# A change to a kernel

A Trainium2 kernel in raw Bass. Each change is traced through the code before it is run; then its result is given, and at the end why.

## The inputs

From the reference program:

~~~python
kernel_name = 'mk_sandwich_d2_jaxref_r8_ec12b3'
~~~

The reference program's inputs, by name, type and shape:

~~~text
L0_attn_x: float32 [4, 512, 256]
L0_attn_rms_w: float32 [256]
L0_attn_wq: float32 [256, 256]
L0_attn_bq: float32 [256]
L0_attn_wk: float32 [256, 256]
L0_attn_bk: float32 [256]
L0_attn_wv: float32 [256, 256]
L0_attn_bv: float32 [256]
L0_attn_wo: float32 [256, 256]
L0_attn_bo: float32 [256]
L0_ffn_Wg: float32 [256, 8]
L0_ffn_w1: float32 [8, 256, 1024]
L0_ffn_w2: float32 [8, 1024, 256]
L1_attn_W_qkv: float32 [768, 256]
L1_attn_W_proj: float32 [256, 256]
L1_ffn_gate_w: float32 [8, 256]
L1_ffn_w_gate: float32 [8, 128, 256]
L1_ffn_w_up: float32 [8, 128, 256]
L1_ffn_w_down: float32 [8, 256, 128]
L1_ffn_sh_gate: float32 [256, 256]
L1_ffn_sh_up: float32 [256, 256]
L1_ffn_sh_down: float32 [256, 256]
L1_ffn_se_gate_w: float32 [1, 256]
~~~

## The kernel

This version passes the check below. Parts that the changes do not touch are left out, as marked.

~~~python
from contextlib import ExitStack
import numpy as np
import concourse.bass as bass
from concourse import mybir
F32 = mybir.dt.float32
BF16 = mybir.dt.bfloat16
F32R = mybir.dt.float32r
I32 = mybir.dt.int32
U32 = mybir.dt.uint32
ALU = mybir.AluOpType
ACT = mybir.ActivationFunctionType
AX_X = mybir.AxisListType.X
P = 128
BATCH, SEQ, D = 4, 512, 256
HEADS, HD = 16, 16
# ... lines 16 to 20 left out
GROUPS = 4
HPG = HEADS // GROUPS
# ... lines 23 to 32 left out
HB = E1 + 2
# ... lines 34 to 36 left out
def held(eng, gate, on, value):
    eng.wait_ge(on, value)
    eng.sem_inc(gate, 1)
class Joining:
    def __init__(self, nc, ctx, keep, tag, then_stats=True, shift=None):
        self.nc, self.keep, self.then_stats, self.shift = nc, keep, then_stats, shift
        sb = lambda n, shape: ctx.enter_context(nc.sbuf_tensor(f"{tag}_{n}", shape, F32))
        sem = lambda n: ctx.enter_context(nc.semaphore(f"{tag}_{n}"))
# ... lines 45 to 125 left out
STACKS = 3
# ... lines 127 to 129 left out
def stack_buffers(sb, rope):
    q_tiles = HPG * (32 if rope else 64) // P
    return {"q_st": [sb(f"q_st{i}", [P, q_tiles, SEQ], F32R) for i in range(STACKS)],
            "k_st": [sb(f"k_st{i}", [P, HPG, SEQ], F32R) for i in range(STACKS)],
            "v": sb("v", [P, 2, TPB, HEADS, VW]), "nm": sb("nm", [P, q_tiles, TPB, P], F32R)}
def need(eng, sem, count):
    if count > 0:
        eng.wait_ge(sem, count)
def max_work(k):
# ... lines 139 to 144 left out
    return [(h, 0, h * P) for h in range(HPG)]
# ... lines 146 to 172 left out
        T = (b - 1) * GROUPS
# ... lines 174 to 187 left out
        T = (b + 1) * GROUPS
# ... lines 189 to 213 left out
    order = first + sorted(start, key=lambda name: start[name]) + final
    fills_at, done_at = {}, {}
    for name in sorted(start, key=lambda name: start[name]):
        T, at = start[name]
# ... lines 218 to 221 left out
def attention_phase(nc, keep, w, layer, route, w1=None, w2=None, early=None, stacks=None, wide=None):
    wide = wide or []
    rope = layer == 0
    scale = 2 * float(HD) ** -0.5 if rope else float(D) ** -0.5
    DIMS = HD // 2 if rope else HD
    SLOT = 32 if rope else 64
    Q_TILES = HPG * SLOT // P
    PER_TILE = HPG // Q_TILES
    ROWS = slice(2, 2 + 3 * DIMS)
    TILE_HEADS = P // DIMS
    PT = 2 * HEADS // TILE_HEADS
# ... lines 233 to 235 left out
    SHARED = TILE_HEADS // HPG
    FILL, FIRST, FINAL, FILLS_AT, DONE_AT = misc_plan(rope, Q_TILES)
    held_sems = []
    with ExitStack() as ctx:
        def sb(name, shape, dt=F32):
            return ctx.enter_context(nc.sbuf_tensor(f"a{layer}_{name}", shape, dt))
        def psum(name, shape, dt=F32):
            return ctx.enter_context(nc.psum_tensor(f"a{layer}_{name}", shape, dt))
        def sem(name):
            held_sems.append(nc.alloc_semaphore(name=f"a{layer}_{name}"))
            return held_sems[-1]
        if not rope:
            w_qk = sb("w_qk", [P, KC, 4, P])
            w_v, w_o = sb("w_v", [P, KC, D]), sb("w_o", [P, KC, D])
        identr = sb("identr", [P, P], F32R)
        if rope:
            w_qk, w_v, w_o, w_g, rms_w = early["qk"], early["v"], early["o"], early["g"], early["rms_w"]
            bias, bias_v, bias_o, rot = early["bias"], early["bias_v"], early["bias_o"], (early["rot1"], early["rot2"])
            part = [sb("part_q", [P, 2, SEQ]), sb("part_k", [P, 2, SEQ])]
            resid = [sb(f"resid{i}", [P, TPB, D]) for i in range(2)]
            w_gc, ones_f = sb("w_gc", [P, KC, E0]), sb("ones_f", [P, P])
        y_t = sb("y_t", [P, KC, SEQ])
        hi, lo = [[sb(f"{n}{i}", [P, SEQ], F32R) for i in range(2)] for n in ("hi", "lo")]
        stacks = stacks or stack_buffers(sb, rope)
        q_st, k_st, v, nm = stacks["q_st"], stacks["k_st"], stacks["v"], stacks["nm"]
        q_less = sb("q_less", [P, Q_TILES, SEQ], F32R)
        probs = sb("probs", [P, PROBS, SEQ])
        nmax = sb("nmax", [P, 2, TPB, HPG])
        pv_sb = sb("pv_sb", [P, SEQ])
        mask_f, masked_s = sb("mask_f", [P, SEQ]), [sb(f"masked_s{i}", [P, SEQ]) for i in range(2)]
        rsum = sb("rsum", [P, TPB, HPG])
        o_t = sb("o_t", [P, KC, SEQ])
        stats, moments = sb("stats", [P, TPB, 6]), sb("moments", [P, 2, TPB, 2])
        var_eps, inv = sb("var_eps", [P, 2, TPB]), sb("inv", [P, TPB])
        ps_a = [psum(f"ps_a{i}", [P, SEQ]) for i in range(A_BANKS)]
        ps_b = [psum(f"ps_b{i}", [P, SEQ]) for i in range(B_BANKS)]
        ps_pv = psum("ps_pv", [P, SEQ])
        ps_m = [psum(f"ps_m{i}", [P, SEQ]) for i in range(M_BANKS)]
        weights_in, cleared_rows, ones_in = sem("weights_in"), sem("cleared_rows"), sem("ones_in")
        mask_wide = sem("mask_wide")
        v_zeroed, v_ready, identr_ready = sem("v_zeroed"), sem("v_ready"), sem("identr_ready")
        y_first, y_ready = sem("y_first"), sem("y_ready")
        m_full, m_free = [[sem(f"{n}{i}") for i in range(M_BANKS)] for n in ("m_full", "m_free")]
        rotated, turned, hi_done, pieces = sem("rotated"), sem("turned"), sem("hi_done"), sem("pieces")
# ... lines 280 to 285 stand in the diff
        sub_stats, x_stats, sub_moments, x_moments = sem("sub_stats"), sem("x_stats"), sem("sub_moments"), sem("x_moments")
        sub_var, x_var, sub_root, x_root = sem("sub_var"), sem("x_var"), sem("sub_root"), sem("x_root")
        normed, joined = sem("normed"), sem("joined")
        scaled_rows, resid_ready, gate_ones = sem("scaled_rows"), sem("resid_ready"), sem("gate_ones")
        shift = keep["shift"][:, 0 if rope else 1, :]
        wide_in, wide_hi, wide_lo = sem("wide_in"), sem("wide_hi"), sem("wide_lo")
        q_zeroed = sem("q_zeroed")
        gates, get_at = route["gates"], route["get_at"]
        if rope:
            n_stats, n_moments = sb("n_stats", [P, TILES, 6]), sb("n_moments", [P, TILES, 2])
            base_root = sem("base_root")
            n_var, n_rms = sb("n_var", [P, TILES]), sb("n_rms", [P, TILES])
            ry_t = sb("ry_t", [P, KC, SEQ])
            logits, ex_in, expd = sb("logits", [P, TILES, E0]), sb("ex_in", [P, TILES, E0 + 2]), sb("expd", [P, TILES, E0 + 2])
            top, top_at, top_atf = sb("top", [P, TILES, 8]), sb("top_at", [P, TILES, 8], U32), sb("top_atf", [P, TILES, 2])
            total, inv_total = sb("total", [P, TILES]), sb("inv_total", [P, TILES])
            numbers = sb("numbers", [P, E0])
            hot, hot_sum = sb("hot", [P, 2, TILES, E0]), sb("hot_sum", [P, TILES, E0], BF16)
            prior = sb("prior", [P, TILES + 1, E0], BF16)
            before, ones = sb("before", [P, P], BF16), sb("ones", [P, P], BF16)
            picked, rank, fits = sb("picked", [P, 2, TILES, E0]), sb("rank", [P, 2, TILES]), sb("fits", [P, 2, TILES])
            slot, far, put_at = sb("slot", [P, 2, TILES]), sb("far", [P, 2, TILES]), sb("put_at", [P, 2, TILES], U32)
            n_chain, n_var_ready, n_root = [[sem(f"{n}{i}") for i in range(2)] for n in ("n_chain", "n_var_ready", "n_root")]
            N_TILES = (slice(TPB, 2 * TPB), slice(2 * TPB, TILES))
            first_in, first_hi, first_lo, second_in = sem("first_in"), sem("first_hi"), sem("first_lo"), sem("second_in")
            route_consts, ry_ready, chain = sem("route_consts"), sem("ry_ready"), sem("chain")
            to_exp, exp_done, hot_ready = sem("to_exp"), sem("exp_done"), sem("hot_ready")
            slots_ready, scattered = sem("slots_ready"), sem("scattered")
        else:
            rows2 = [sb(f"rows2_{i}", [P, 2, D]) for i in range(DEEP)]
            c_stats, c_moments = sb("c_stats", [P, TPB, 6]), sb("c_moments", [P, 2, TPB, 2])
            c_var, c_inv = sb("c_var", [P, 2, TPB]), sb("c_inv", [P, TPB])
            gathered = [sem(f"gathered{i}") for i in range(DEEP)]
            scaled_done, summed, c_joined = sem("scaled_done"), sem("summed"), sem("c_joined")
            c_stats_done, c_moments_done, c_var_ready, c_root = [
                [sem(f"{n}{i}") for i in range(2)] for n in ("c_stats_done", "c_moments_done", "c_var_ready", "c_root")]
        SHARE = wide[0][1].shape[-1] // BATCH if wide else 1
        wide_raw = [sb(f"wide_raw{n}", [P, KC, SHARE]) for n in range(len(wide))]
        scratch = w["scratch"]
        def wide_cols(a, b):
            return a[:, :, b * SHARE:(b + 1) * SHARE]
        def bank(name):
            return ps_m[FILL[name][0]]
        def filled(eng, name):
            eng.wait_ge(m_full[FILL[name][0]], FILL[name][1] + 1)
        def emptied(eng, name):
            eng.wait_ge(m_free[FILL[name][0]], FILL[name][1] + 1)
        def free(name):
            return m_free[FILL[name][0]]
        def tile(a, n):
# ... lines 336 to 341 stand in the diff
            if not rope:
                for dst, src in ((w_qk[:, :, :, :], w["qk"]), (w_v[:, :, :], w["v"]), (w_o[:, :, :], w["o"])):
                    sp.dma_start(dst, src).then_inc(weights_in, 16)
            def load_wide(b):
                if b > 0:
                    sp.wait_ge(wide_lo, b * len(wide))
                for n, (src, _, _) in enumerate(wide):
                    sp.dma_start(wide_raw[n][:, :, :], wide_cols(src, b)).then_inc(wide_in, 16)
            def store_pieces(b, at):
                j = ORDER[at]
                sp.wait_ge(hi_done, b * PT + (at + 1))
                rows = slice(0, 2) if j < PT // 2 else slice(0, 3, 2)
                rest = 2 if j < PT // 2 else 1
                sp.dma_start(scratch[b % 2, j, rows].rearrange("r p s -> p r s"),
                             hi[at % 2][:, :].bitcast(F32).unsqueeze(1).to_broadcast([P, 2, SEQ]))\
# ... lines 357 to 362 stand in the diff
                    sp.wait_ge(b_full, (t - STACKS + 1) * PROBS)
                elif not rope or t > 0:
                    if not rope or t == 2:
                        sp.wait_ge(q_zeroed, 1 if rope else t + 1)
                    sp.wait_ge(ones_in, t * HPG if rope else (t + 1) * HPG)
                for which in range(2):
                    if g % SHARED == 0:
                        sp.wait_ge(pieces_out[which], 16 * b * PT + 32 * (g // SHARED + 1))
                    for h in range(HPG):
                        tile_no, at = divmod(g * HPG + h, TILE_HEADS)
                        base = h % PER_TILE * SLOT
                        rows = slice(base + ROWS.start, base + ROWS.stop)
                        dst = (q_st[t % STACKS][rows, h // PER_TILE, :], k_st[t % STACKS][rows, h, :])[which]
                        src = scratch[b % 2, which * (PT // 2) + tile_no].rearrange("r (d h) s -> r d h s", h=TILE_HEADS)
                        sp.dma_start(dst.bitcast(F32), src[:, :, at, :].rearrange("r d s -> (r d) s"))\
                          .then_inc(first_keys[h] if t == 0 and which == 1 else stacked[t % STACKS], 16)
            def clear_slots(first, last):
                for m in range(first, last):
                    e, at = divmod(m, 2)
                    slots = w["dispatched"][e * CAP:(e + 1) * CAP, :].rearrange("(p t) d -> p t d", t=CT)
                    a, n = at * CLEAR, min(CLEAR, CT - at * CLEAR)
                    sp.dma_start(slots[:, a:a + n, :], sub[:, TILES - CLEAR:TILES - CLEAR + n, :])\
# ... lines 385 to 393 stand in the diff
                load_stacks(t)
            for T in range(STEPS):
                b, g = divmod(T, GROUPS)
                if STACKS <= T + 1 < STEPS:
                    load_stacks(T + 1)
                if rope and T < 6:
                    clear_slots(3 * T, 3 * T + 3)
                if rope and T == 9:
                    sp.dma_start(w1["raw"][:, :, :], w["w1"][0].rearrange("(c p) f -> p c f", p=P)).then_inc(first_in, 16)
                if rope and T == 12:
                    sp.dma_start(w2["raw"][:, :, :], w["w2"][0].rearrange("(c p) d -> p c d", p=P)).then_inc(second_in, 16)
                if g in (1, 2) and b + 1 < BATCH:
                    for at in range(PT):
                        if (at == PT - 1) == (g == 2):
                            store_pieces(b + 1, at)
                if wide and g == 3 and b + 1 < BATCH:
                    load_wide(b + 1)
            if rope:
                sp.wait_ge(second_in, 16)
                sp.wait_ge(scattered, 16 * 2 * TILES)
                sp.dma_start(w1["rows"][:, :, :], w["dispatched"][0:CAP, :].rearrange("(p t) d -> p t d", t=CT))\
                  .then_inc(keep["first_rows"], 16)
        @block.gpsimd
        def _(pool):
            def normalise(b, i):
                n = b * TPB + i
                if i == 0 and rope:
                    pool.wait_ge(n_chain[min(b, 2) - 1], 3)
                    pool.wait_ge(n_root[min(b, 2) - 1], 1)
                elif i == 0:
                    pool.wait_ge(c_root[1], b + 1)
                if b == BATCH - 1 and i == 0 and rope:
                    pool.wait_ge(keep["cleared"], 16 * (E0 + 1) * -(-CT // CLEAR))
                nc.gpsimd.tensor_scalar(tile(sub, n), tile(x, n), mean[:, n:n + 1],
                                        (rin if rope else rstd)[:, n:n + 1], ALU.subtract, ALU.mult).then_inc(y_ready, 1)
            def causal(t, n):
                pool.wait_ge(exps, t * PROBS + (4, 8, 8, 10)[n])
                blocks = (probs[:, 0:4, 0:P], probs[:, 4:8, 0:P], probs[:, 4:8, 3 * P:SEQ],
                          probs[:, 8:10, :].rearrange("p k (h n) -> p (k h) n", h=2)[:, :, 0:P])[n]
                nc.gpsimd.affine_select(out=blocks, in_=blocks, compare_op=ALU.is_ge, fill=0.0, base=0,
                                        pattern=[[0, HPG], [1, P]], channel_multiplier=-1).then_inc(masked, 1)
# ... lines 435 to 438 left out
            def lower(b, which):
                pool.wait_ge(hi_done, b * 2 + which + 1)
                nc.gpsimd.tensor_tensor(lo[which][:, :], part[which][:, 0, :], hi[which][:, :].bitcast(F32),
                                        ALU.subtract).then_inc(pieces, 1)
# ... lines 443 to 460 left out
            def route_tables():
                nc.gpsimd.iota(numbers[:, :], [[1, E0]], base=0, channel_multiplier=0,
# ... lines 463 to 467 left out
                nc.gpsimd.affine_select(out=before[:, :], in_=before[:, :], compare_op=ALU.is_gt, fill=0.0, base=0,
# ... lines 469 to 475 left out
            def first_lower(n):
                pool.wait_ge(first_hi, n + 1)
                cols = (slice(None), n // 2, slice(n % 2 * SEQ, (n % 2 + 1) * SEQ))
                nc.gpsimd.tensor_tensor(w1["lo"][cols], w1["raw"][cols], w1["hi"][cols].bitcast(F32),
# ... lines 480 to 555 left out
                        first_lower(2 * (T - 11) + (s > 3))
                    if rope and T in (15, 16) and s in (3, 8):
                        scatter(2 * (T - 15) + s // 8)
                    if rope and b + 1 < BATCH:
                        if g == 1 and s == 6:
                            turn(b + 1, 0)
                        if g == 1 and s == 10:
                            lower(b + 1, 0)
                        if g == 2 and s == 3:
                            turn(b + 1, 1)
                        if g == 2 and s == 5:
                            lower(b + 1, 1)
                    if wide and g == 2 and s in (4, 6) and b < BATCH:
                        n = s // 2 - 2
                        pool.wait_ge(wide_hi, b * len(wide) + n + 1)
                        nc.gpsimd.tensor_tensor(wide_cols(wide[n][2], b), wide_raw[n][:, :, :],
                                                wide_cols(wide[n][1], b).bitcast(F32), ALU.subtract).then_inc(wide_lo, 1)
            if rope:
                for n in range(4, 10):
                    scatter(n)
                root(0, BATCH - 1)
                scatter(10)
                root(1, BATCH - 1)
                scatter(11)
                for n in range(12, TILES):
                    scatter(n)
                pool.wait_ge(scattered, 16 * 2 * TILES)
        @block.scalar
        def _(act):
            def y_evac(b, c):
                name = ("yt", b, c)
                filled(act, name)
                if rope:
                    nc.scalar.mul(y_t[:, c, :], bank(name)[:, :], rms_w[:, c:c + 1]).then_inc(free(name), 1)
                else:
                    nc.scalar.copy(y_t[:, c, :], bank(name)[:, :]).then_inc(free(name), 1)
            def buffer_free(b, j):
                need(act, pieces_out[j % 2], 32 * (b * PT // 2 + j // 2))
# ... lines 594 to 599 stand in the diff
                filled(act, name)
                buffer_free(b, at)
                nc.scalar.copy(hi[at % 2][:, :], bank(name)[:, :]).then_inc(hi_done, 1)
            def v_evac(b, i):
                name = ("v", b, i)
                filled(act, name)
                if b < 2 and i == 0:
                    act.wait_ge(v_ready, 1)
                nc.scalar.copy(v[:, b % 2, 2 * i:2 * i + 2, :, 0:HD],
                               bank(name)[:, :].rearrange("p (i h d) -> p i h d", i=2, d=HD)).then_inc(free(name), 1)
            def less_evac(t, n):
                name = ("nm", t, n)
                filled(act, name)
                nc.scalar.copy(q_less[:, n, :], bank(name)[:, :]).then_inc(free(name), 1)
            def o_evac(b, c):
                name = ("ot", b, c)
                filled(act, name)
                if rope:
                    nc.scalar.activation(o_t[:, c, :], bank(name)[:, :], ACT.Identity,
                                         bias=bias_v[:, c:c + 1]).then_inc(free(name), 1)
                else:
                    nc.scalar.copy(o_t[:, c, :], bank(name)[:, :]).then_inc(free(name), 1)
            def out_evac(b, half):
                name = ("out", b, half)
                filled(act, name)
                n = b * TPB + 2 * half
                nc.scalar.copy(sub[:, n:n + 2, :], bank(name)[:, :].rearrange("p (i d) -> p i d", i=2))\
                    .then_inc(free(name), 1)
            def route_evac(b, c):
                name = ("rt", b, c)
                filled(act, name)
                if b > 0:
                    filled(act, ("lg", b - 1, 0))
                nc.scalar.copy(ry_t[:, c, :], bank(name)[:, :]).then_inc(free(name), 1)
            def scaled(b, i):
                n = b * TPB + i
                if b == 0 and i == 0:
                    act.wait_ge(base_root, 1)
                elif i == 0:
# ... lines 639 to 653 left out
            def evac(name):
# ... lines 655 to 657 left out
                elif kind == "rt":
                    route_evac(b, n)
                elif kind == "pr" and not rope:
                    upper_evac(b, n)
                elif kind == "v":
                    v_evac(b, n)
                elif kind == "ot":
                    o_evac(b, n)
                elif kind == "out" and not rope:
                    out_evac(b, n)
            def level(which, like):
                shape = list(like.shape)
                source = keep["level"][:, which:which + 1]
                for _ in shape[2:]:
                    source = source.unsqueeze(1)
                return source.to_broadcast(shape)
            def clear_stack(i, count):
                nc.scalar.copy(k_st[i][:, :, :], level(0, k_st[i][:, :, :])).then_inc(cleared_rows, 1)
                nc.scalar.copy(q_st[i][:, :, :], level(0, q_st[i][:, :, :])).then_inc(q_zeroed, 1)
                act.wait_ge(cleared_rows, count)
                put_ones(i)
            def put_ones(i):
                for h in range(HPG):
                    base = h % PER_TILE * SLOT
                    rows = k_st[i][base:base + SLOT, h, :]
                    nc.scalar.copy(rows, keep["level"][base:base + SLOT, 1:2].to_broadcast([SLOT, SEQ])).then_inc(ones_in, 1)
            def clear_values(count):
                for b in range(2):
                    for i in range(TPB):
                        nc.scalar.copy(v[:, b, i, :, HD:VW], level(0, v[:, b, i, :, HD:VW])).then_inc(v_zeroed, 1)
                act.wait_ge(v_zeroed, count)
                for b in range(2):
                    last = nc.scalar.copy(v[:, b, :, :, HD:HD + 1].rearrange("p i h c -> p i (h c)"),
                                          level(1, v[:, b, :, :, HD:HD + 1].rearrange("p i h c -> p i (h c)")))
                last.then_inc(v_ready, 1)
            if not rope:
                clear_stack(0, 1)
                nc.scalar.copy(nm[:, :, :, :], level(0, nm[:, :, :, :])).then_inc(v_zeroed, 1)
                clear_values(2 * TPB + 1)
                for i in range(1, STACKS):
                    clear_stack(i, i + 1)
            if rope:
                act.wait_ge(keep["early_in"]["rms_w"], 16)
            for c in range(KC):
                y_evac(0, c)
            if rope:
                put_ones(1)
                clear_stack(2, 1)
# ... lines 706 to 711 stand in the diff
            for i in range(2):
                v_evac(0, i)
            if not rope:
                for j in ORDER[2:4]:
                    upper_evac(0, j)
            else:
                act.wait_ge(keep["early_in"]["bias_v"], 16)
            for T in range(STEPS + 2):
                b, g = divmod(T, GROUPS)
                for s in range(MAXES):
                    for name in DONE_AT.get((T, s), ()):
                        if name[0] == "nm":
                            less_evac(T - 1, name[2])
                    if prob_at(T, s):
                        t, k = prob_at(T, s)
                        act.wait_ge(b_full, t * PROBS + k + 1)
                        if k in (0, 4, 8):
                            need(act, pv_done, (t - 1) * 3 + (k // 4 + 1))
                        nc.scalar.activation(probs[:, k, :], ps_b[k % B_BANKS][:, :], ACT.Exp,
                                             scale=scale).then_inc(exps, 1)
                    for name in DONE_AT.get((T, s), ()):
                        if name[0] not in ("nm", "otr"):
                            evac(name)
                    if s == 6 and 0 <= T - 2 < STEPS:
                        act.wait_ge(pv_done, (T - 2) * 3 + 3)
                        if T - 3 >= 0:
                            filled(act, ("otr", T - 3, 0))
                        nc.scalar.copy(pv_sb[:, :], ps_pv[:, :]).then_inc(pv_copied, 1)
                    if not rope and T < 8 and g == 1 and s in (4, 6, 8, 10):
                        combine_scale((b + 2) * TPB + s // 2 - 2)
                    if rope and (T, s) in ((13, 9), (14, 9)):
                        route_exp(T - 13)
                    if rope and g == 0 and b < BATCH and s in (1, 3, 6, 8):
                        scaled(b, (1, 3, 6, 8).index(s))
                    if rope and (T, s) in ((10, 5), (10, 8), (11, 5), (11, 9)):
                        n = 2 * (T - 10) + s // 8
                        cols = (slice(None), n // 2, slice(n % 2 * SEQ, (n % 2 + 1) * SEQ))
                        act.wait_ge(first_in, 16)
                        nc.scalar.copy(w1["hi"][cols], w1["raw"][cols]).then_inc(first_hi, 1)
                    if rope and b + 1 < BATCH:
                        if g == 1 and s == 8:
                            upper(b + 1, 0)
                        if g == 2 and s == 4:
                            upper(b + 1, 1)
                    if wide and g == 1 and s in (3, 6) and b < BATCH:
                        n = s // 3 - 1
                        act.wait_ge(wide_in, 32 * (b + 1))
                        nc.scalar.copy(wide_cols(wide[n][1], b), wide_raw[n][:, :, :]).then_inc(wide_hi, 1)
            for c in range(KC):
                o_evac(BATCH - 1, c)
            if rope:
                route_exp(2)
                for c in range(KC):
                    route_evac(BATCH - 1, c)
                route_exp(BATCH - 1)
            else:
                for half in range(2):
                    out_evac(BATCH - 1, half)
        @block.tensor
        def _(pe):
            def mask(ps, at):
                return nc.tensor.matmul(ps[:, at:at + P], identb[:, :], mask_q[:, :], start=False, stop=True,
                                        skip_group_check=True)
            def max_unit(t, k):
                n = t * MAXES + k
                ps = ps_a[n % A_BANKS]
# ... lines 778 to 784 stand in the diff
                                            skip_group_check=True)
                    if k == 10:
                        last = mask(ps, at + i * P)
                last.then_inc(a_full, 1)
            def prob_unit(t, k):
                n = t * PROBS + k
                ps = ps_b[n % B_BANKS]
                need(pe, exps, n - B_BANKS + 1)
                if k == 0 or (k == 2 and Q_TILES == 2):
                    emptied(pe, ("nm", t, k // 2))
                for h, j, at in prob_work(k):
                    wd = SEQ - j * P
                    last = nc.tensor.matmul(ps[:, at:at + wd], k_st[t % STACKS][:, h, j * P:(j + 1) * P],
                                            q_less[:, h // PER_TILE, j * P:SEQ], start=True, stop=True,
                                            skip_group_check=True)
                last.then_inc(b_full, 1)
            def less(t, n):
                name = ("nm", t, n)
                need(pe, free(name), FILL[name][1])
                if n == 0:
                    pe.wait_ge(nm_ready, t + 1)
                ps = bank(name)
                for i in range(TPB):
                    nc.tensor.matmul(ps[:, i * P:(i + 1) * P], nm[:, n, i, :], identr[:, :], start=(i == 0), stop=False,
                                     skip_group_check=True)
                nc.tensor.matmul(ps[:, :], identr[:, :], q_st[t % STACKS][:, n, :], start=False, stop=True,
                                 skip_group_check=True).then_inc(m_full[FILL[name][0]], 1)
            def pv(t, j):
                b, g = divmod(t, GROUPS)
                for h in range(HPG):
                    at = j * P
                    rhs = {0: probs[:, h, :], 1: probs[:, 4 + h, 0:3 * P], 3: probs[:, 4 + h, 3 * P:SEQ],
                           2: probs[:, 8 + h // 2, (h % 2) * 2 * P:(h % 2) * 2 * P + 2 * P]}[j]
                    last = nc.tensor.matmul(ps_pv[h * VW:(h + 1) * VW, at:SEQ], v[:, b % 2, j, g * HPG + h, :], rhs,
                                            start=(j == 0), stop=(j == 2), skip_group_check=True)
                return last
            def o_transposes(t):
                name = ("otr", t, 0)
# ... lines 823 to 827 left out
            def fill(name, half):
# ... lines 829 to 834 left out
                elif kind == "otr":
                    o_transposes(b)
                elif kind == "lg":
# ... lines 838 to 847 left out
                elif kind == "gc":
# ... lines 849 to 852 left out
                elif kind == "rk":
# ... lines 854 to 859 left out
                elif kind in ("yt", "ot", "rt"):
                    if kind == "rt":
                        pe.wait_ge(joined, b * TPB + 1)
                    elif kind == "yt":
# ... lines 864 to 874 left out
                elif kind == "pr":
# ... lines 876 to 901 left out
                if not rope and t + 2 < STEPS:
                    max_unit(t + 2, 2)
                pe.wait_ge(masked, t * 4 + 3)
                pv(t, 1)
                pv(t, 3).then_inc(pv_done, 1)
            if not rope:
                pe.wait_ge(weights_in, 16 * 3)
            def fill_whole(name):
                for part in range(PARTS.get(name[0], 1)):
                    fill(name, part)
            if rope:
                turn_identity(nc, ps_b[1], ident, 4)
            else:
                pe.wait_ge(c_root[0], 1)
                turn_identity(nc, ps_b[1], ident, 22)
            for i in range(TPB):
                pe.wait_ge(y_first, i + 1)
                for c in range(KC):
                    last = nc.tensor.transpose(bank(("yt", 0, c))[:, i * P:(i + 1) * P], sub[:, i, c * P:(c + 1) * P],
                                               ident[:, :])
                    if i == TPB - 1:
                        last.then_inc(m_full[FILL["yt", 0, c][0]], 1)
            if rope:
                turn_identity(nc, ps_b[1], ident, 6)
            for name in FIRST[KC:]:
                if rope and name in (("pr", 0, 0), ("v", 0, 0)):
                    pe.wait_ge(keep["early_in"]["qk" if name[0] == "pr" else "v"], 16)
                fill_whole(name)
            if rope:
                for n in ("o", "g"):
                    pe.wait_ge(keep["early_in"][n], 16)
            pe.wait_ge(identr_ready, 1)
            turn_identity(nc, ps_b[1], ident, 30 if rope else 14)
            for T in range(STEPS + 2):
                for s in range(MAXES):
                    if T < STEPS:
                        if s == 0:
                            if not rope and T < STACKS:
# ... lines 940 to 946 stand in the diff
                            turn_identity(nc, ps_b[1], ident, 12)
                    if prob_at(T, s):
                        prob_unit(*prob_at(T, s))
                    if not rope and s == 1:
                        if 0 <= T - 2 < STEPS:
                            values_of_old(T - 2)
                        elif T < STEPS:
                            max_unit(T, 2)
                    for name, half in FILLS_AT.get((T, s), ()):
                        fill(name, half)
                    if rope and s == 2 and 0 <= T - 2 < STEPS:
                        values_of_old(T - 2)
                    if s == 5 and 0 <= T - 2 < STEPS:
                        pe.wait_ge(masked, (T - 2) * 4 + 4)
                        pv(T - 2, 2).then_inc(pv_done, 1)
            for name in FINAL:
                if name == ("rt", BATCH - 1, 0):
                    turn_identity(nc, ps_b[1], ident, 36)
                elif rope and name in (("ot", BATCH - 1, 0), ("out", BATCH - 1, 0)):
                    pe.wait_ge(exps, STEPS * PROBS)
                    turn_identity(nc, ps_b[1], ident, 6)
                fill_whole(name)
            if rope:
                turn_identity(nc, ps_b[1], ident, 143)
        @block.vector
        def _(dve):
            def first_rows():
                for i in range(TPB):
                    nc.vector.tensor_scalar(tile(sub, i), tile(x, i), mean[:, i:i + 1], (rin if rope else rstd)[:, i:i + 1],
                                            ALU.subtract, ALU.mult).then_inc(y_first, 1)
            def small_constants():
                nc.vector.tensor_copy(identr[:, :], ident[:, :]).then_inc(identr_ready, 1)
                nc.vector.memset(mask_f[:, 0:SEQ - P], 0.0).then_inc(mask_wide, 1)
                nc.vector.tensor_copy(mask_f[:, SEQ - P:SEQ], mask_q[:, :]).then_inc(mask_wide, 1)
                dve.wait_ge(mask_wide, 2)
            def rotate(b, j):
                name = ("pr", b, j)
                filled(dve, name)
                if j % 2 == 0:
                    need(dve, pieces, (b - 1) * 2 + j // 2 + 1)
# ... lines 987 to 994 left out
            def lower_first():
                dve.wait_ge(hi_done, 2)
                dve.wait_ge(pieces, 1)
                nc.vector.tensor_tensor(lo[1][:, :], part[1][:, 0, :], hi[1][:, :].bitcast(F32),
                                        ALU.subtract).then_inc(pieces, 1)
            def lower_evac(b, j):
                name, at = ("pr", b, j), ORDER.index(j)
                dve.wait_ge(hi_done, b * PT + at + 1)
                nc.vector.tensor_tensor(lo[at % 2][:, :], bank(name)[:, :], hi[at % 2][:, :].bitcast(F32),
                                        ALU.subtract).then_inc(free(name), 1)
                dve.wait_ge(free(name), FILL[name][1] + 1)
                dve.sem_inc(pieces, 1)
# ... lines 1007 to 1011 left out
            def unit_max(t, k):
# ... lines 1013 to 1031 left out
                nc.vector.tensor_reduce(nmax[:, t % 2, 0, :], ps[:, :].rearrange("p (h n) -> p h n", h=HPG), AX_X, ALU.max,
                                        negate=True).then_inc(a_free, 1)
            def split_max(t):
# ... lines 1035 to 1037 left out
                cols = nm[:, :, :, :].rearrange("p q i (h c) -> p q i h c", c=SLOT)
# ... lines 1039 to 1046 left out
            def o_norm(t):
# ... lines 1048 to 1050 left out
                ps = bank(name)[:, :].rearrange("p (i h c) -> p i h c", h=HPG, c=VW)
                nc.vector.reciprocal(rsum[:, :, :], ps[:, :, :, HD]).then_inc(rsum_ready, 1)
                dve.wait_ge(rsum_ready, t + 1)
                nc.vector.tensor_tensor(
                    sub[:, b * TPB:(b + 1) * TPB, g * HPG * HD:(g + 1) * HPG * HD].rearrange("p i (h d) -> p i h d", d=HD),
                    ps[:, :, :, 0:HD],
                    rsum[:, :, :].unsqueeze(3).to_broadcast([P, TPB, HPG, HD]), ALU.mult).then_inc(free(name), 1)
# ... lines 1058 to 1209 left out
            def evac(name):
# ... lines 1211 to 1213 left out
                elif kind == "out" and rope:
                    out_evac(b, n)
                elif kind == "otr":
                    o_norm(b)
                elif kind == "lg":
                    choose_top(b)
                elif kind == "rk":
                    place(b)
                elif kind == "gc":
# ... lines 1223 to 1356 left out
def setup_phase(nc, keep, x_in, early, stacks, w):
    x, ident, identb = keep["x"], keep["ident"], keep["identb"]
    with ExitStack() as ctx:
        filled, built = ctx.enter_context(nc.semaphore("filled")), ctx.enter_context(nc.semaphore("built"))
        rows_zeroed = ctx.enter_context(nc.semaphore("rows_zeroed"))
        ones_put, pads_zeroed = ctx.enter_context(nc.semaphore("ones_put")), ctx.enter_context(nc.semaphore("pads_zeroed"))
        q_st, k_st, nm = stacks["q_st"], stacks["k_st"], stacks["nm"]
# ... lines 1364 to 1374 left out
        def _(act):
# ... lines 1376 to 1379 left out
            for h in range(HPG):
                rows = slice(h * 32, h * 32 + 32)
                nc.scalar.copy(k_st[0][rows, h, :], keep["level"][rows, 1:2].to_broadcast([32, SEQ])).then_inc(ones_put, 1)
        @block.vector
        def _(dve):
            nc.vector.memset(k_st[0][:, :, :].bitcast(F32), 0.0).then_inc(rows_zeroed, 1)
            nc.vector.memset(nm[:, :, :, :].bitcast(F32), 0.0).then_inc(pads_zeroed, 1)
            nc.vector.memset(q_st[0][:, :, :].bitcast(F32), 0.0).then_inc(pads_zeroed, 1)
        @block.gpsimd
        def _(pool):
# ... lines 1390 to 1395 left out
            for m in (ident, identb):
                nc.gpsimd.affine_select(out=m[:, :], in_=m[:, :], compare_op=ALU.not_equal, fill=1.0, base=0,
                                        pattern=[[-1, P]], channel_multiplier=1).then_inc(built, 1)
            nc.gpsimd.affine_select(out=keep["mask_q"][:, :], in_=keep["mask_q"][:, :], compare_op=ALU.is_ge, fill=NEG,
                                    base=0, pattern=[[-1, P]], channel_multiplier=1).then_inc(built, 1)
            nc.gpsimd.memset(keep["sub"][:, TILES - CLEAR:TILES, :], 0.0).then_inc(built, 1)
def norm_phase(nc, keep, stacks, x_in, early, w):
    x, mean, rstd, rin = keep["x"], keep["mean"], keep["rstd"], keep["rin"]
    lo, hi = 0, TPB
    with ExitStack() as ctx:
        def sb(n, shape, dt=F32):
            return ctx.enter_context(nc.sbuf_tensor(f"norm_{n}", shape, dt))
        def sem(n):
            return ctx.enter_context(nc.semaphore(f"norm_{n}"))
# ... lines 1410 to 1434 left out
        def _(act):
            q, k = stacks["q_st"][1], stacks["k_st"][1]
            nc.scalar.copy(k[:, :, :], keep["level"][:, 0:1].unsqueeze(1).to_broadcast([P, HPG, SEQ])).then_inc(stack_zeroed, 1)
# ... lines 1438 to 1440 left out
        def _(pool):
            pool.wait_ge(var_ready, 1)
            nc.gpsimd.tensor_tensor(rin[:, lo:hi], var_rms[:, :], minus_half[:, :].to_broadcast([P, TPB]),
                                    ALU.pow).then_inc(root_ready, 1)
        @block.vector
        def _(dve):
# ... lines 1447 to 1451 left out
            for n in range(TPB):
                if n % TPB == 0:
                    dve.wait_ge(keep["x_loaded"][n // TPB], 16)
                last = nc.vector.bn_stats(stats[:, n, :], x[:, lo + n, :])
# ... lines 1456 to 1461 left out
            nc.vector.tensor_scalar(rstd[:, lo:hi], moments[:, :, 1], EPS, None, ALU.add).then_inc(var_ready, 1)
            after(nc.vector.tensor_copy(mean[:, lo:hi], moments[:, :, 0]))
# ... lines 1464 to 1483 left out
def expert_phase(nc, keep, w, w1, w2):
# ... lines 1485 to 1490 left out
    with ExitStack() as ctx:
        def sb(n, shape, dt=F32):
            return ctx.enter_context(nc.sbuf_tensor(f"exp_{n}", shape, dt))
        def sem(n):
            return ctx.enter_context(nc.semaphore(f"exp_{n}"))
# ... lines 1496 to 1498 left out
        x_t = [sb(f"x_t_{n}", [P, KC * CAP], F32R) for n in ("hi", "lo")]
        h = [sb(f"h_{n}", [P, FC, CAP], F32R) for n in ("hi", "lo")]
# ... lines 1501 to 1561 left out
        def _(pool):
            pool.sem_inc(w1_ready, 1)
            def lower(of, hi_ready, count, ready):
                held(pool, gate, hi_ready, count)
                nc.gpsimd.tensor_tensor(of["lo"][:, :, :], of["raw"][:, :, :], of["hi"][:, :, :].bitcast(F32),
# ... lines 1567 to 1572 left out
        def _(act):
            def t_upper(it, p, n):
                src, dst = t_block(n)
                act.wait_ge(t_full, fills(it, p, T_FILLS, n + 1))
                nc.scalar.copy(x_t[0][:, dst], ps_t[(p * T_FILLS + n) % T_BANKS][:, src]).then_inc(t_hi, 1)
            def upper(of, loaded, count, ready):
                act.wait_ge(loaded, count)
                nc.scalar.copy(of["hi"][:, :, :], of["raw"][:, :, :]).then_inc(ready, 1)
# ... lines 1581 to 1596 left out
        def _(dve):
# ... lines 1598 to 1600 left out
            def t_lower(it, p, n):
                src, dst = t_block(n)
                dve.wait_ge(t_hi, fills(it, p, T_FILLS, n + 1))
                nc.vector.tensor_tensor(x_t[1][:, dst], ps_t[(p * T_FILLS + n) % T_BANKS][:, src],
                                        x_t[0][:, dst].bitcast(F32), ALU.subtract).then_inc(t_free, 1)
# ... lines 1606 to 1628 left out
        def _(pe):
# ... lines 1630 to 1637 left out
            def hidden(it, p):
                for f in range(FC):
                    for half in range(2):
                        pe.wait_ge(u_free, fills(it, p, U_FILLS, 2 * f + half + 1))
                        for c in range(KC):
                            for n, (i, j) in enumerate(PASSES):
                                last = nc.tensor.matmul(ps_u[(2 * f + half) % U_BANKS][:, 0:HALF],
                                                        (w1["hi"], w1["lo"])[i][:, c, f * P:(f + 1) * P],
# ... lines 1646 to 1649 left out
            def outputs(it, p, t):
# ... lines 1651 to 1655 left out
                for f in range(FC):
# ... lines 1657 to 1660 left out
                    last = nc.tensor.matmul(bank[:, 0:D], h[1][:, f, rows_at], w2["hi"][:, f, :], start=False,
# ... lines 1662 to 1679 left out
def dense_phase(nc, keep, w, wide, out):
# ... lines 1681 to 1687 left out
    with ExitStack() as ctx:
# ... lines 1689 to 1692 left out
        def sem(n):
            return ctx.enter_context(nc.semaphore(f"dense_{n}"))
        def pair(n, shape):
            return [sb(f"{n}_{part}", shape, F32R) for part in ("hi", "lo")]
# ... lines 1697 to 1702 left out
        diff, two = sb("diff", [P, 2, TPB]), sb("two", [P, 2, TPB])
# ... lines 1704 to 1763 left out
        def _(pool):
            nc.gpsimd.iota(numbers[:, :], [[1, E1]], base=0, channel_multiplier=0,
# ... lines 1766 to 1960 left out
        def _(dve):
# ... lines 1962 to 2037 left out
            for m in range(BLOCKS + 1):
# ... lines 2039 to 2053 left out
                if m > 0:
                    of, e = divmod(m - 1, HB)
                    if of == 0:
                        dve.wait_ge(x_full, m)
                    elif e < NE and e % 3 == 0:
                        dve.wait_ge(rows_in[of % 2][e // 3], 16 * ((of + 1) // 2))
# ... lines 2060 to 2062 left out
                    weights = ps_x[:, :] if of == 0 else mix_rows[of % 2][:, min(e, E1), :]
# ... lines 2064 to 2101 left out
def program(nc, io, out):
    with ExitStack() as ctx:
# ... lines 2104 to 2115 left out
        with ExitStack() as moe:
            w1 = {part: moe.enter_context(nc.sbuf_tensor(f"w1_{part}", [P, KC, FF], F32 if part == "raw" else F32R))
                  for part in ("raw", "hi", "lo")}
            w1["rows"] = moe.enter_context(nc.sbuf_tensor("exp_rows0", [P, CT, D], F32))
# ... lines 2120 to 2123 left out
            with ExitStack() as soon:
                early = {n: soon.enter_context(nc.sbuf_tensor(f"early_{n}", shape, F32))
                         for n, shape in (EARLY | SECOND).items()}
                stacks = stack_buffers(lambda n, shape, dt=F32: soon.enter_context(nc.sbuf_tensor(f"a0_{n}", shape, dt)), True)
# ... lines 2128 to 2131 left out
            w2 |= {"hi": w2["both"][:, :, 0, :], "lo": w2["both"][:, :, 1, :]}
            expert_phase(nc, keep, experts, w1, w2)
        wide = [(io[f"m1_{n}"], *(ctx.enter_context(nc.sbuf_tensor(f"w_{n}_{part}", [P, KC, HB * H1], F32R))
                                  for part in ("hi", "lo"))) for n in ("gate", "up")]
# ... lines 2136 to 2172 left out
~~~

## The check

Each version is built for the chip and then run in the instruction-level simulator with its race detector on. The run must end, and the outputs must be finite and agree with the reference within bounds. A version can fail by a data race, a semaphore race, a deadlock, NaN or inf, wrong values, a read of memory that it has not written, or a refusal by the build. The simulator fills memory that was never written with NaN and refuses most reads of bytes that still belong to an earlier tile.

## Change 1, to the kernel above

~~~diff
--- before.py
+++ after.py
@@ -280,6 +280,8 @@
         pieces_out = [sem(f"pieces_out{i}") for i in range(2)]
         stacked = [sem(f"stacked{i}") for i in range(STACKS)]
         first_keys = [sem(f"first_keys{h}") for h in range(HPG)]
+        first_query = sem("first_query")
+        KEY_PIECES = 3 if rope else 1
         a_full, a_free, b_full, exps = sem("a_full"), sem("a_free"), sem("b_full"), sem("exps")
         nm_hi, nm_ready = sem("nm_hi"), sem("nm_ready")
         masked, pv_done, pv_copied, rsum_ready = sem("masked"), sem("pv_done"), sem("pv_copied"), sem("rsum_ready")
@@ -336,6 +338,13 @@
             return a[:, n, :]
         def flat(a):
             return a.rearrange("p i h -> p (i h)")
+        def piece_rows(eng, which, h, n, of):
+            base = h % PER_TILE * SLOT + ROWS.start + n * DIMS
+            dst = (q_st[0][base:base + DIMS, h // PER_TILE, :], k_st[0][base:base + DIMS, h, :])[which]
+            eng.dma_start(dst.bitcast(F32), of[which][h:P:TILE_HEADS, :].bitcast(F32))\
+               .then_inc((first_query, first_keys[h])[which], 16)
+        def stacks_in(T):
+            return 16 * HPG * (2 * (T // STACKS + 1) - (0 if T % STACKS else 2 if rope else 1))
         block = ctx.enter_context(nc.Block())
         @block.sync
         def _(sp):
@@ -357,6 +366,10 @@
                   .then_inc(pieces_out[at % 2], 16)
                 sp.wait_ge(pieces, b * PT + (at + 1))
                 sp.dma_start(scratch[b % 2, j, rest], lo[at % 2][:, :].bitcast(F32)).then_inc(pieces_out[at % 2], 16)
+            def first_lower_rows(which):
+                sp.wait_ge(pieces, which + 1)
+                for h in range(HPG):
+                    piece_rows(sp, which, h, 1 if which else 2, lo)
             def load_stacks(t):
                 b, g = divmod(t, GROUPS)
                 if t >= STACKS:
@@ -385,9 +398,17 @@
                       .then_inc(keep["cleared"], 16)
             if wide:
                 load_wide(0)
+            if rope:
+                sp.wait_ge(hi_done, 1)
+                for h in range(HPG):
+                    for n in range(2):
+                        piece_rows(sp, 0, h, n, hi)
+                for which in range(2):
+                    first_lower_rows(which)
             for at in range(2):
                 store_pieces(0, at)
-            load_stacks(0)
+            if not rope:
+                load_stacks(0)
             for at in range(2, PT):
                 store_pieces(0, at)
             for t in range(1, STACKS):
@@ -594,6 +615,11 @@
             def upper(b, which):
                 act.wait_ge(turned, b * 2 + which + 1)
                 buffer_free(b, which)
+                if b == 1 and which == 0:
+                    act.wait_ge(first_query, 16 * 3 * HPG)
+                elif b == 1:
+                    for h in range(HPG):
+                        act.wait_ge(first_keys[h], 16 * 3)
                 nc.scalar.copy(hi[which][:, :], part[which][:, 0, :]).then_inc(hi_done, 1)
             def upper_evac(b, j):
                 name, at = ("pr", b, j), ORDER.index(j)
@@ -706,6 +732,10 @@
                 upper(0, 0)
                 clear_values(2 * TPB)
                 upper(0, 1)
+                act.wait_ge(hi_done, 2)
+                for h in range(HPG):
+                    for n in (0, 2):
+                        piece_rows(act, 1, h, n, hi)
             else:
                 for j in ORDER[0:2]:
                     upper_evac(0, j)
@@ -778,7 +808,7 @@
                 need(pe, a_free, n - A_BANKS + 1)
                 for h, i, at in max_work(k):
                     if n < HPG:
-                        pe.wait_ge(first_keys[h], 16)
+                        pe.wait_ge(first_keys[h], 16 * KEY_PIECES)
                     wd = (i + 1) * P
                     last = nc.tensor.matmul(ps[:, at:at + wd], q_st[t % STACKS][:, h // PER_TILE, i * P:wd],
                                             k_st[t % STACKS][:, h, 0:wd], start=True, stop=(k < 10),
@@ -940,7 +970,10 @@
                                 pe.wait_ge(ones_in, (T + 1) * HPG)
                             elif rope and T in (1, 2):
                                 pe.wait_ge(ones_in, T * HPG)
-                            pe.wait_ge(stacked[T % STACKS], 16 * HPG * (2 * (T // STACKS + 1) - (T % STACKS == 0)))
+                            if rope and T == 0:
+                                pe.wait_ge(first_query, 16 * 3 * HPG)
+                            else:
+                                pe.wait_ge(stacked[T % STACKS], stacks_in(T))
                         if rope or s != 2:
                             max_unit(T, s)
                         elif T == 0:
~~~

### Trace

1. Hunks, in order.
 - 280: new semaphore `first_query`; `KEY_PIECES` is 3 with rope, else 1.
 - 336: new `piece_rows`, a DMA from strided rows of `hi`/`lo` into `q_st[0]` or `k_st[0]`; new `stacks_in(T)`.
 - 357: new `first_lower_rows`, which sends `lo` rows after a wait on `pieces`.
 - 385: with rope, SP sends the rows of stack 0 directly and `load_stacks(0)` is gone; without rope it stays.
 - 594: `upper(1, which)` gains waits on `first_query` and `first_keys`.
 - 706: ACT sends the `hi` key rows.
 - 778: the key wait becomes `16 * KEY_PIECES`.
 - 940: PE waits on `first_query` at T=0, otherwise on `stacks_in(T)`.

2. Constants with rope: DIMS=8, SLOT=32, Q_TILES=4*32/128=1, PER_TILE=4, ROWS=2..26, TILE_HEADS=16, PT=2, SHARED=16/4=4. Without rope KEY_PIECES is 1 and `stacks_in` subtracts 1 when T%3==0, which is the old formula. That layer keeps its behaviour.

3. Do the direct rows hold the same values as the scratch route? The old source is `r (d h) s`, head `at`, so partitions d*16+h for d=0..7. `of[which][h:P:TILE_HEADS, :]` names h, h+16, ..., h+112: the same 8 rows. Query scratch rows were hi, hi, lo (`slice(0, 2)`, rest 2); now n=0,1 from `hi` and n=2 from `lo`. Key rows were hi, lo, hi; now n=0,2 from `hi` and n=1 from `lo`. Destinations: head 3, n=2 gives base 96+2+16=114, rows 114..121, within the old 98..121. Layout agrees.

4. Are the operands legal? The source steps partitions in dim 0 only, with [8, 512] on both sides, and fp32 bitcast on both, so no cast. SP and ACT are HWDGE issuers. The Trainium skill's DMA page takes partitions from dim 0, and this pattern obeys that.

5. Counts. `first_query`: 4 heads times 2 `hi` plus 4 `lo` makes 12 DMAs, 192 = 16*3*HPG. `first_keys[h]`: two from ACT plus one from SP makes 48 = 16*KEY_PIECES. Every wait takes the full total, so no partial sum of several DMAs can meet it. `stacked[0]`: load_stacks(3) adds 8 DMAs = 128, and stacks_in(3)=64*(4-2)=128; T=6 gives 64*(6-2)=256. `stacked[1]` at T=1 needs 128, and at T=4 256. These match.

6. Are sources written before they are read? SP waits `hi_done` 1, which `upper(0, 0)` raises. `first_lower_rows(0)` waits `pieces` 1 and (1) waits `pieces` 2; `lower_first` itself waits `pieces` 1, so the two increments come in order. ACT waits `hi_done` 2 before reading `hi[1]`, covering its own copy. No early read here.

7. Can batch 1 overwrite a source still in flight? `upper(1, 0)` waits `first_query` 192, covering both `hi[0]` and `lo[0]` reads; `upper(1, 1)` waits all four keys at 48. `lower(1, 0)` waits `hi_done` 3 and `lower(1, 1)` waits 4, each behind those waits. Closed by the added lines.

8. Is the destination ready? Stack 0 is cleared and given its ones in the setup block, before this block. The old `load_stacks(0)` with rope took neither branch on `ones_in` at t=0 either, and the ACT copies in this block fill stacks 1 and 2 only (`put_ones(1)`, `clear_stack(2, 1)`). The PE consumers wait on the counts of step 5.

9. What waits went away with `load_stacks(0)`? At t=0, b=0, g=0 it ran, for which=0 and 1, under `if g % SHARED == 0`, the line `sp.wait_ge(pieces_out[which], 16 * b * PT + 32 * (g // SHARED + 1))`, that is `pieces_out[0]` >= 32 and `pieces_out[1]` >= 32. Those waits stood on SP after the four stores of `store_pieces(0, 0)` and `(0, 1)`, each before every load of the tile of scratch[0] that it counts. With rope the call is now skipped.

10. Does another wait cover the next loads? Follow SP: `store_pieces(0, 0)` waits `hi_done` 1, issues the hi store to scratch[0, 0, 0:2], waits `pieces` 1, issues the lo store; `(0, 1)` does likewise for scratch[0, 1]. `range(2, PT)` is empty. Then `load_stacks(1)`: t < STACKS, so no `b_full`; t=1 waits `ones_in` >= 4; g=1 and 1 % 4 is not 0, so there is no wait on `pieces_out`. Its DMAs read scratch[0, 0] and scratch[0, 1] at heads 4..7. `load_stacks(2)` has g=2: it waits `q_zeroed` 3 and `ones_in` 8, again not `pieces_out`. At T=2 `load_stacks(3)` has g=3 and none either. The first `pieces_out` wait on SP is at t=4, for 64, about batch 1.

11. Could something else imply that the stores landed? `ones_in` 4 and 8 come from ACT copies placed before `upper(0, 0)`, so they say nothing about the stores. `hi_done` and `pieces` say the SBUF sources are ready, not that DRAM holds them. `first_query` and `first_keys` count the direct DMAs, not the stores, and SP waits on neither. ACT's `buffer_free(1, ...)` waits `pieces_out` 32, but later and on ACT, and nothing carries that back to SP before t=1.

12. Does the shared SP queue order store before load? The Trainium skill's DMA page says two DMAs on one queue are not ordered for a read after a write, and that the completion semaphore is what orders them. So the stores to scratch[0] and the reads in `load_stacks(1)` are unordered accesses to the same DRAM. In program order the last lo key store is followed at once by those loads, so the overlap is real.

13. Weighing: counts, layouts and buffer reuse hold. The lost `pieces_out` waits leave a write and a read of `scratch` with no order between them, present on every schedule as a missing edge. Stale or unwritten scratch bytes could follow, but the race comes first. The forecast is a data race in DRAM between the piece stores of batch 0 and the loads of stack 1.

Verdict before the run: it fails with a data race (chance of passing: 6 in 100).

### Result

The version failed with a data race.

~~~text
RaceCondition: Single-core race (core 0)
READ(scratch0) without proper synchronization with prior op WRITE(scratch0) that updates a0_pieces_out0 to 16, but this READ only waited on a0_pieces_out0 >= 0. Both are SDMA packets (numbered per (queue, engine) ring, over the whole run, in the order their producers registered them): prior is packets on HWDGE queue of SP (qSPDynamicHW) engines 0,1,2,3,4,5,6,7,8,9,10,11,12,13,14,15 (#30 on engine 0); current is packets on HWDGE queue of SP (qSPDynamicHW) engines 0,1,2,3,4,5,6,7,8,9,10,11 (#34 on engine 0): the two DMAs spray these bytes over their engines differently (or the simulator does not [cut]
Prior Instruction I-200 :  SP DMACopy wait:S[a0_hi_done]>=1 out=[dt.float32@scratch0_set:[[512, 128], [65536, 2], [1, 512]]] in=[dt.float32@a0_hi0_set:[[512, 128], [0, 2], [1, 512]]] queue=qSPDynamicHW mode=Copy oob_is_err=True cce_op=AluOpType.bypass single_packet=False ant_dge_precooked=True  update:S[a0_pieces_out0]+=16
Current Instruction I-208 :  SP DMACopy wait:S[a0_ones_in]>=4 out=[dt.float32@a0_q_st1_set+1024:[[512, 24], [1, 512]]] in=[dt.float32@scratch0_set+2048:[[8192, 24], [1, 512]]] queue=qSPDynamicHW mode=Copy oob_is_err=True cce_op=AluOpType.bypass single_packet=False ant_dge_precooked=True  update:S[a0_stacked1]+=16
~~~

## Trying a fix

Steps 9 to 12 found it: I-200 is the batch 0 query store that raises `a0_pieces_out0` to 16, and I-208 is the stack 1 load (`a0_stacked1`) that waits only `a0_ones_in` >= 4. The repair restores a wait of 32 on both `pieces_out` semaphores before those loads.

~~~diff
--- before.py
+++ after.py
@@ -380,5 +380,5 @@
                     sp.wait_ge(ones_in, t * HPG if rope else (t + 1) * HPG)
                 for which in range(2):
-                    if g % SHARED == 0:
+                    if g % SHARED == 0 or (rope and t == 1):
                         sp.wait_ge(pieces_out[which], 16 * b * PT + 32 * (g // SHARED + 1))
                     for h in range(HPG):
~~~

At t=1 the formula gives 0 + 32 * (1 // 4 + 1) = 32, the whole of the two batch 0 stores on each semaphore. Stacks 2 and 3 follow on SP, and t=4 waits for 64. All counted stores are issued earlier, and batch 1 stores are issued after the wait, so neither a deadlock nor a semaphore race should arise. The remaining risk is a second fault among the new direct row DMAs, which the first message may have hidden. Chance of passing: 88 in 100.

The patched version passed the check.

The patched version passed, in the simulator and not on a chip. The patch cures the fault: with rope, each `pieces_out` semaphore reaches 32 before the loads of t=1 that read the tile it counts, and t=2 and t=3 follow on SP. The direct row copies of stack 0 stay. No other printed load needs a wait added.

## Why change 1 failed

The Trainium skill's DMA page decides the case: a DMA that reads what an earlier DMA wrote needs that DMA's full completion count, and a shared queue does not order the two. Before the change, `load_stacks(0)` ran first and waited for each `pieces_out`, which protected the loads of t=1, 2 and 3 as well. A chip could read stale scratch into the stacks (not run).

The trace in hindsight. The forecast was right. Steps 9 to 12 decided it: the removed call carried the only early waits on `pieces_out`, and `load_stacks(1)` has none. Recounted: 32 at t=0, 64 at t=4, `ones_in` 4 and 8, 192 for `first_query`, 48 per key, and 128 and 256 for `stacked`. One detail is false: step 10 has `load_stacks(2)` wait for `q_zeroed` 3, but with rope `sp.wait_ge(q_zeroed, 1 if rope else t + 1)` waits for 1. That wait concerns the cleared query stack and not the stores, so the verdict does not depend on it. The result agrees with step 11's answer to the question whether something else implied that the stores had landed. The trace named no second fault, and none showed after the repair. The patched version keeps the direct row copies and counts of steps 3 to 8 unchanged, which supports those closings in the simulator. The deciding finding rested on printed lines; the batch 0 calls of `lower` and `lower_first`, on which step 6 leans, are left out.

To carry over. When the first call of a loop-like loader is replaced by another path, list the semaphore waits inside that call and check whether later calls from the same issuing engine relied on them, especially waits guarded by an index condition such as `g % SHARED == 0`.
